# A change to a kernel

A Trainium2 kernel in raw Bass. Each change is traced through the code before it is run; then its result is given, and at the end why.

## The inputs

From the reference program:

~~~python
kernel_name = 'mk_gnn_ffn_d1_gnn_r8_c108a9'
~~~

The reference program's inputs, by name, type and shape:

~~~text
x: float32 [6250, 256]
src: int32 [206250]
dst: int32 [206250]
L0_gnn_W_heads: float32 [8, 64, 256]
L0_gnn_b_heads: float32 [8, 64]
L0_gnn_a_heads: float32 [8, 128]
L0_gnn_g_heads: float32 [8, 64]
L0_gnn_beta_heads: float32 [8, 64]
L0_gnn_W_out: float32 [256, 512]
L0_gnn_b_out: float32 [256]
L0_gnn_a_out: float32 [512]
L0_gnn_g_out: float32 [256]
L0_gnn_beta_out: float32 [256]
L0_ffn_router_w: float32 [8, 256]
L0_ffn_w1: float32 [8, 256, 256]
L0_ffn_b1: float32 [8, 256]
L0_ffn_w2: float32 [8, 256, 256]
L0_ffn_b2: float32 [8, 256]
~~~

## The kernel

This version passes the check below. Parts that the changes do not touch are left out, as marked.

~~~python
import concourse.bass as bass
from concourse import mybir
from contextlib import ExitStack
FP32 = mybir.dt.float32
BF16 = mybir.dt.bfloat16
FP16 = mybir.dt.float16
I32 = mybir.dt.int32
U16 = mybir.dt.uint16
U32 = mybir.dt.uint32
ALU = mybir.AluOpType
ACT = mybir.ActivationFunctionType
AX = mybir.AxisListType
P = 128
NODES = 6250
FEAT = 256
HEADS = 8
HDIM = 64
HD = HEADS * HDIM
EDGES = 206250
# ... lines 20 to 22 left out
BLOCKS = -(-NODES // P)
LAST = NODES - (BLOCKS - 1) * P
CHUNK_BLOCKS = 7
CHUNKS = BLOCKS // CHUNK_BLOCKS
assert CHUNKS * CHUNK_BLOCKS == BLOCKS
EP = max(p for p in range(1, P + 1) if EDGES % p == 0)
ECOLS = EDGES // EP
PARTS = 6
PCOLS = ECOLS // PARTS
assert PARTS * PCOLS == ECOLS
PART_TILES = (EP * PCOLS + 2 * (P - 1) * BLOCKS) // P
GROUP = 4
RING = 6
STEPS = -(-((EDGES + P * BLOCKS) // P) // GROUP) * GROUP
# ... lines 37 to 40 left out
NOWHERES = 4
# ... lines 42 to 47 left out
class Chain:
    def __init__(self, eng, sem, base=0):
        self.eng, self.sem, self.base, self.n = eng, sem, base, 0
    def mark(self, ins):
        ins.then_inc(self.sem, 1)
        self.n += 1
    def wait(self):
        self.eng.wait_ge(self.sem, self.base + self.n)
def hold(eng, sem, value, scratch):
    eng.wait_ge(sem, value)
    eng.sem_inc(scratch, 1)
def column(ap, width):
    return ap.unsqueeze(2).to_broadcast([ap.shape[0], ap.shape[1], width])
def middle(ap, count):
    return ap.unsqueeze(1).to_broadcast([ap.shape[0], count, ap.shape[1]])
class Stage:
    def __init__(self, nc, ctx, sems, name):
        self.nc, self.ctx, self.sems, self.name = nc, ctx, sems, name
    def sb(self, name, shape, dt=FP32):
        return self.ctx.enter_context(self.nc.sbuf_tensor(f"{self.name}_{name}", shape, dt))
    def ps(self, name, shape, dt=FP32):
        return self.ctx.enter_context(self.nc.psum_tensor(f"{self.name}_{name}", shape, dt))
    def sem(self, name):
        return self.sems.enter_context(self.nc.semaphore(f"{self.name}_{name}"))
# ... lines 72 to 74 left out
    st = Stage(nc, ctx, sems, "const")
    k = {
        "ident": st.sb("ident", [P, P]),
        "iota": st.sb("iota", [P, P]),
        "iota_p": st.sb("iota_p", [P, 1]),
        "eps": st.sb("eps", [P, 1]),
# ... lines 81 to 96 left out
def project_heads(nc, sems, k, x, w_heads, b_heads, a_heads, table1, s_src1):
    with ExitStack() as ctx:
        st = Stage(nc, ctx, sems, "proj")
        x_raw = st.sb("x_raw", [P, CHUNK_BLOCKS, FEAT])
        centred = st.sb("centred", [P, CHUNK_BLOCKS, FEAT])
        squares = st.sb("squares", [P, CHUNK_BLOCKS, FEAT])
        normed = st.sb("normed", [P, CHUNK_BLOCKS, FEAT])
        mean = st.sb("mean", [P, CHUNK_BLOCKS])
        spread = st.sb("spread", [P, CHUNK_BLOCKS])
# ... lines 106 to 111 left out
        b_row = st.sb("b_row", [P, HD])
        ba_row = st.sb("ba_row", [P, 2 * HEADS])
        normed_t = st.sb("normed_t", [P, 2, FEAT])
        rows = st.sb("rows", [P, 2, ROW1])
        ps_t = st.ps("ps_t", [P, 2, 512])
        ps_h = st.ps("ps_h", [P, 2, 512])
        ps_s = st.ps("ps_s", [P, 2, 512])
        w_loaded, b_loaded, a_zeroed, a_loaded = (st.sem(n) for n in ("w_loaded", "b_loaded", "a_zeroed", "a_loaded"))
        x_loaded, vec, is_centred, is_squared, std_ready = (
            st.sem(n) for n in ("x_loaded", "vec", "is_centred", "is_squared", "std_ready"))
        var_ready, is_normed, b_widened = st.sem("var_ready"), st.sem("is_normed"), st.sem("b_widened")
        w_turned, w_kept, wa_made, wa_kept = (st.sem(n) for n in ("w_turned", "w_kept", "wa_made", "wa_kept"))
        turned, turn_kept, products, rows_made = (st.sem(n) for n in ("turned", "turn_kept", "products", "rows_made"))
        pool_held = st.sem("pool_held")
        stored = [st.sem("stored0"), st.sem("stored1")]
        VEC = 3
# ... lines 128 to 150 left out
            def chunk(c):
                last = isinstance(c, int)
                for b in range(CHUNK_BLOCKS):
                    sp.wait_ge(rows_made, c * CHUNK_BLOCKS + b + 1)
                    n = LAST if last and b == CHUNK_BLOCKS - 1 else P
                    first = c * (CHUNK_BLOCKS * P) + b * P
                    at = slice(first, first + n) if last else bass.ds(first, n)
                    sp.dma_start(table1[at, :], rows[0:n, b % 2, :]).then_inc(stored[b % 2], 16)
# ... lines 159 to 181 left out
            def chunk(c):
                last = isinstance(c, int)
                seq = Chain(dve, vec, c * VEC)
                dve.wait_ge(x_loaded, 16 * (CHUNKS + 1) if last else c * 16 + 16)
                seq.mark(nc.vector.tensor_reduce(mean[:, :], x_raw[:, :, :], AX.X, ALU.add))
                seq.wait()
                seq.mark(nc.vector.tensor_scalar(mean[:, :], mean[:, :], 1.0 / FEAT, None, ALU.mult))
                seq.wait()
                nc.vector.tensor_tensor(centred[:, :, :], x_raw[:, :, :], column(mean[:, :], FEAT),
                                        ALU.subtract).then_inc(is_centred, 1)
                dve.wait_ge(is_squared, c + 1)
                nc.vector.tensor_reduce(spread[:, :], squares[:, :, :], AX.X, ALU.add).then_inc(var_ready, 1)
                dve.wait_ge(std_ready, c + 1)
                seq.mark(nc.vector.reciprocal(spread[:, :], spread[:, :]))
                seq.wait()
                nc.vector.tensor_tensor(normed[:, :, :], centred[:, :, :], column(spread[:, :], FEAT),
                                        ALU.mult).then_inc(is_normed, 1)
                for b in range(CHUNK_BLOCKS):
                    g = c * CHUNK_BLOCKS + b
                    dve.wait_ge(products, g + 1)
                    use = c * (4 if b % 2 == 0 else 3) + b // 2
                    dve.wait_ge(stored[b % 2], use * 16 + 16)
                    nc.vector.tensor_tensor(rows[:, b % 2, 0:HD], ps_h[:, b % 2, :], b_row[:, :], ALU.add)
                    nc.vector.tensor_tensor(rows[:, b % 2, HD:ROW1], ps_s[:, b % 2, HEADS:2 * HEADS],
                                            ba_row[:, HEADS:2 * HEADS], ALU.add)
                    at = g if last else bass.ds(g, 1)
                    out = s_src1[:, at, :] if last else s_src1[:, at, :].rearrange("p o h -> p (o h)")
                    nc.vector.tensor_tensor(out, ps_s[:, b % 2, 0:HEADS], ba_row[:, 0:HEADS],
                                            ALU.add).then_inc(rows_made, 1)
                assert seq.n == VEC
# ... lines 212 to 221 left out
            def chunk(c):
                act.wait_ge(is_centred, c + 1)
                nc.scalar.activation(squares[:, :, :], centred[:, :, :], ACT.Square).then_inc(is_squared, 1)
                act.wait_ge(var_ready, c + 1)
                nc.scalar.activation(spread[:, :], spread[:, :], ACT.Sqrt, bias=k["eps"][:, :],
                                     scale=1.0 / FEAT).then_inc(std_ready, 1)
                for b in range(CHUNK_BLOCKS):
                    g = c * CHUNK_BLOCKS + b
                    act.wait_ge(turned, g + 1)
                    nc.scalar.activation(normed_t[:, b % 2, :], ps_t[:, b % 2, 0:FEAT], ACT.Copy).then_inc(turn_kept, 1)
            both(act, chunk)
        @block.tensor
        def _(pe):
# ... lines 235 to 237 left out
                    ins = nc.tensor.transpose(ps_h[:, f, q * P:(q + 1) * P], w_rows[:, q, f * P:(f + 1) * P], k["ident"][:, :])
# ... lines 239 to 251 left out
            def chunk(c):
                pe.wait_ge(is_normed, c + 1)
                def turn(b):
                    for f in range(FEAT // P):
                        ins = nc.tensor.transpose(ps_t[:, b % 2, f * P:(f + 1) * P], normed[:, b, f * P:(f + 1) * P],
                                                  k["ident"][:, :])
                    ins.then_inc(turned, 1)
                turn(0)
                for b in range(CHUNK_BLOCKS):
                    g = c * CHUNK_BLOCKS + b
                    pe.wait_ge(turn_kept, g + 1)
                    if b >= 2:
                        pe.wait_ge(rows_made, g - 1)
                    if b + 1 < CHUNK_BLOCKS:
                        turn(b + 1)
                    for f in range(FEAT // P):
                        nc.tensor.matmul(ps_h[:, b % 2, :], normed_t[:, b % 2, f * P:(f + 1) * P], w_t[:, f, :],
                                         start=f == 0, stop=f == FEAT // P - 1)
                    for f in range(FEAT // P):
                        ins = nc.tensor.matmul(ps_s[:, b % 2, 0:2 * HEADS], normed_t[:, b % 2, f * P:(f + 1) * P],
                                               wa[:, f, :], start=f == 0, stop=f == FEAT // P - 1)
                    ins.then_inc(products, 1)
            both(pe, chunk)
def sort_edges(nc, sems, k, src, dst, node_of, local_of, step_info):
    with ExitStack() as ctx:
        st = Stage(nc, ctx, sems, "sort")
# ... lines 278 to 283 left out
        low, high = st.sb("low", [EP, ECOLS]), st.sb("high", [EP, ECOLS])
        place = st.sb("place", [EP, PARTS, PCOLS])
        lane, tile = (src_i[:, n * PCOLS:(n + 1) * PCOLS].bitcast(FP32) for n in range(2))
# ... lines 287 to 290 left out
        before = st.sb("before", [P, P])
# ... lines 292 to 307 left out
        done = st.sb("done", [P, 1])
# ... lines 309 to 317 left out
        count_tiles_h = st.sb("count_tiles_h", [EP, PART_TILES], FP16)
        lanes_h = st.sb("lanes_h", [EP, P], FP16)
# ... lines 320 to 325 stand in the diff
        packed = st.sb("packed", [P, PART_TILES])
        TB = -(-PART_TILES // P)
# ... lines 328 to 331 left out
        def later(row, rows, dt):
            at = member_all[:, row * 2 * STEPS:(row + rows) * 2 * STEPS]
            return at.bitcast(dt).rearrange("p (r s) -> p r s", r=rows)
# ... lines 335 to 337 left out
        nowhere = goes_to[0:1, 0, :]
        block_row = st.sb("block_row", [1, STEPS + 2])
# ... lines 340 to 347 stand in the diff
        ps_r = [ps_b[:, 0, :], ps_b[:, 1, :], ps_c[:, 0, :], ps_c[:, 1, :]]
        block = st.block()
        @block.sync
        def _(sp):
            sp.dma_start(src_i[:, :], src.rearrange("(p t) -> p t", p=EP)).then_inc(s["loaded"], 16)
            sp.dma_start(dst_i[:, :], dst.rearrange("(p t) -> p t", p=EP)).then_inc(s["loaded"], 16)
        @block.gpsimd
        def _(pool):
# ... lines 356 to 386 left out
        def _(dve):
            seq = Chain(dve, s["vec"])
            dve.wait_ge(s["shaped"], 2)
            nc.vector.tensor_copy(before_b[:, :], before[0:EP, :]).then_inc(s["cast"], 1)
            nc.vector.tensor_tensor(row_of[:, :, :], column(k["ident"][:, 0:BLOCKS], P), column(k["ident"][:, 64:64 + BLOCKS], P),
                                    ALU.add).then_inc(s["cast"], 1)
# ... lines 393 to 456 left out
                    nc.vector.tensor_scalar(mask[:, slot, :], key[:, cols], which, None, ALU.is_equal).then_inc(s["masked"], 1)
# ... lines 458 to 486 left out
            for part in range(PARTS):
# ... lines 488 to 492 left out
                seq.mark(nc.vector.tensor_copy(lane[:, :], scratch_i[:, 0:PCOLS]))
                seq.mark(nc.vector.tensor_copy(tile[:, :], place_i[:, :]))
                seq.wait()
                with dve.Fori(0, PCOLS // COLUMNS) as i:
                    for j in range(COLUMNS):
                        n = i * COLUMNS + j
                        slot = j % SLOTS
# ... lines 500 to 509 stand in the diff
                if part:
                    dve.wait_ge(s["packed_turned"], part * TB)
                nc.vector.scalar_tensor_tensor(packed[:, :], high_sb[:, :], float(DST_LOW), ps_a[:, part % 2, 0:PART_TILES],
                                               ALU.mult, ALU.add).then_inc(s["packed_made"], 1)
                nc.vector.tensor_scalar(reached[:, :], count_tiles[:, 0:PART_TILES], first_tile[:, part:part + 1], None,
                                        ALU.is_ge).then_inc(s["reach_made"], 1)
                dve.wait_ge(s["step_known"], part + 1)
# ... lines 517 to 576 left out
        def _(act):
            nc.scalar.activation(block_row[:, :], k["iota"][0:1, 0:1].to_broadcast([1, STEPS + 2]), ACT.Copy, bias=-1.0)\
                .then_inc(s["row_cleared"], 1)
            for part in range(PARTS):
                act.wait_ge(s["numbered"], part + 1)
                nc.scalar.activation(total[:, :], ps_d[:, 0, 0:PCOLS], ACT.Copy).then_inc(s["totals_out"], 1)
            act.wait_ge(s["step_made"], 1)
            act.wait_ge(s["row_cleared"], 1)
            for h, ps in enumerate((ps_c, ps_d)):
                nc.scalar.activation(block_row[:, 1 + 2 * h * QUARTER:1 + 2 * (h + 1) * QUARTER]
# ... lines 587 to 592 stand in the diff
                nc.scalar.activation(high_sb[:, :], ps_b[:, part % 2, 0:PART_TILES], ACT.Copy).then_inc(s["high_out"], 1)
                for t in range(TB):
                    w = min(P, PART_TILES - t * P)
                    act.wait_ge(s["packed_turned"], part * TB + t + 1)
                    nc.scalar.activation(packed_t[0:w, part, t, :], ps_c[0:w, (part * TB + t) % 2, 0:P], ACT.Copy)\
                        .then_inc(s["turn_out"], 1)
        @block.tensor
        def _(pe):
            pe.sem_inc(s["slot_used"], SLOTS)
# ... lines 602 to 604 left out
            for part in range(PARTS):
# ... lines 606 to 608 left out
                def count(b, turn):
                    hold(pe, s["is_member"], turn + 1, s["held_pe"])
                    off = b * PCOLS
                    here = member[:, off:off + PCOLS] if isinstance(b, int) else member[:, bass.ds(off, PCOLS)]
# ... lines 613 to 626 left out
                def rank(b, slot, turn):
                    hold(pe, s["rank_used"], turn + 1, s["held_pe"])
                    off = b * PCOLS
                    here = member[:, off:off + PCOLS] if isinstance(b, int) else member[:, bass.ds(off, PCOLS)]
# ... lines 631 to 648 left out
            for part in range(PARTS):
                if part >= 2:
                    pe.wait_ge(s["packed_made"], part - 1)
                    pe.wait_ge(s["high_out"], part - 1)
                both_numbers = [ps[:, part % 2, 0:PART_TILES] for ps in (ps_a, ps_b)]
                for ps in both_numbers:
                    nc.tensor.matmul(ps, zeros_h[:, 0:P], zeros_h[:, :], start=True, stop=False)
                with pe.Fori(0, PCOLS // COLUMNS) as i:
# ... lines 657 to 662 stand in the diff
                for ps in both_numbers:
                    ins = nc.tensor.matmul(ps, zeros_h[:, 0:P], zeros_h[:, :], start=False, stop=True)
                ins.then_inc(s["swept"], 1)
                pe.wait_ge(s["packed_made"], part + 1)
                if part == 0:
                    pe.wait_ge(s["block_known"], 2)
# ... lines 669 to 673 left out
                    nc.tensor.transpose(ps_c[0:w, n % 2, 0:P], packed[:, t * P:t * P + w], k["ident"][:, :])\
# ... lines 675 to 691 left out
def aggregate(nc, sems, k, name, table, row, width, heads, s_src, node_of, local_of, step_info, sums_of, loads=()):
    with ExitStack() as ctx:
        st = Stage(nc, ctx, sems, name)
        rows = st.sb("rows", [P, RING, GROUP, row])
# ... lines 696 to 722 left out
        def _(sp):
# ... lines 724 to 728 left out
        def _(pool):
# ... lines 730 to 814 left out
        def _(pe):
# ... lines 816 to 819 left out
            def turn(g, u):
# ... lines 821 to 824 left out
                    ins = nc.tensor.transpose(ps_t[:, j, :], hot[:, u, j, :], k["ident"][:, :])
                ins.then_inc(s["turned"], 1)
            def load_blocks(g):
                _, blocks = nc.values_load_multi_w_load_instructions(
# ... lines 829 to 839 left out
            def load_step(step):
                _, banks_of = nc.values_load_multi_w_load_instructions(
# ... lines 842 to 847 left out
            def body(g, r, u):
                for j in range(GROUP):
                    step = g * GROUP + j
# ... lines 851 to 864 left out
def project_out(nc, sems, k, sums1, g_heads, beta_heads, w_out, b_out, a_out, table2, s_src2):
    with ExitStack() as ctx:
        st = Stage(nc, ctx, sems, "mid")
        NORMS = CHUNK_BLOCKS * HEADS
        WIDE = CHUNK_BLOCKS * HD
        OUT = FEAT + 2
# ... lines 871 to 876 stand in the diff
        w_t = st.sb("w_t", [P, KQ, OUT])
        a_cols = st.sb("a_cols", [P, RQ, 2])
        b_col = st.sb("b_col", [P, RQ])
        b_wide = st.sb("b_wide", [P, RQ, P])
        b_row = st.sb("b_row", [P, OUT])
        turned_sb = st.sb("turned_sb", [P, 2, HD])
        rows = st.sb("rows", [P, 2, ROW2])
# ... lines 884 to 898 stand in the diff
            return ap.rearrange("p (b f) -> p b f", f=HD)
        @block.sync
        def _(sp):
# ... lines 902 to 913 left out
            def chunk(c):
                last = isinstance(c, int)
                for b in range(CHUNK_BLOCKS):
                    sp.wait_ge(s["rows_made"], c * CHUNK_BLOCKS + b + 1)
                    n = LAST if last and b == CHUNK_BLOCKS - 1 else P
                    first = c * (CHUNK_BLOCKS * P) + b * P
                    at = slice(first, first + n) if last else bass.ds(first, n)
                    sp.dma_start(table2[at, :], rows[0:n, b % 2, :]).then_inc(stored[b % 2], 16)
            both(sp, chunk)
            for half, uses in ((0, CHUNKS * 4), (1, CHUNKS * 3)):
                sp.wait_ge(stored[half], 16 * (uses + 1))
        @block.gpsimd
# ... lines 926 to 937 stand in the diff
            nc.vector.memset(rows[:, :, :], 0.0).then_inc(s["b_widened"], 1)
# ... lines 939 to 980 stand in the diff
            for q in range(KQ):
                act.wait_ge(s["w_turned"], 1)
                nc.scalar.activation(w_t[:, q, 0:FEAT], (ps_t, ps_h)[q // 2][:, q % 2, 0:FEAT], ACT.Copy).then_inc(s["w_kept"], 1)
            act.wait_ge(s["wa_made"], 1)
# ... lines 985 to 1001 stand in the diff
            pe.wait_ge(s["w_loaded"], 48)
            for q in range(KQ):
                for r in range(RQ):
                    ins = nc.tensor.transpose((ps_t, ps_h)[q // 2][:, q % 2, r * P:(r + 1) * P], w_rows[:, r, q * P:(q + 1) * P],
                                              k["ident"][:, :])
            ins.then_inc(s["w_turned"], 1)
# ... lines 1008 to 1011 left out
            pe.wait_ge(s["b_widened"], 2)
            for r in range(RQ):
                ins = nc.tensor.matmul(ps_w[:, 1, 0:2], b_wide[:, r, :], a_cols[:, r, :], start=r == 0, stop=r == RQ - 1)
            ins.then_inc(s["wa_made"], 1)
# ... lines 1016 to 1026 stand in the diff
                    g = c * CHUNK_BLOCKS + b
                    pe.wait_ge(s["turn_kept"], g + 1)
                    if b >= 2:
                        pe.wait_ge(s["rows_made"], g - 1)
                    if b + 1 < CHUNK_BLOCKS:
                        turn(b + 1)
                    for q in range(KQ):
                        ins = nc.tensor.matmul(ps_h[:, b % 2, 0:OUT], turned_sb[:, b % 2, q * P:(q + 1) * P], w_t[:, q, :],
                                               start=q == 0, stop=q == KQ - 1)
                    ins.then_inc(s["products"], 1)
            both(pe, chunk)
def experts(nc, sems, k, sums2, x, g_out, beta_out, router_w, w1_sb, b1, w2_sb, b2, out):
    with ExitStack() as ctx:
        st = Stage(nc, ctx, sems, "moe")
        B = CHUNK_BLOCKS
        KQ = FEAT // P
        TOKENS = B * P
        HALF = TOKENS // 2
        WIDE = B * FEAT
        first = st.sb("first", [P, WIDE])
        work = st.sb("work", [P, WIDE])
        tokens = st.sb("tokens", [P, WIDE])
        result = st.sb("result", [P, WIDE])
        x_raw = st.sb("x_raw", [P, WIDE])
        tokens_t = st.sb("tokens_t", [P, KQ, TOKENS])
        hidden = st.sb("hidden", [P, 2, KQ, TOKENS])
        mean, spread = st.sb("mean", [P, B]), st.sb("spread", [P, B])
        g_row, beta_row = st.sb("g_row", [P, FEAT]), st.sb("beta_row", [P, FEAT])
# ... lines 1055 to 1064 left out
        combine = st.sb("combine", [P, B, EXPERTS])
        combine_t = st.sb("combine_t", [EXPERTS, TOKENS])
        ps_h = st.ps("ps_h", [P, 4, 512])
# ... lines 1068 to 1078 stand in the diff
                chunk(c)
            chunk(CHUNKS - 1)
        def by_block(ap):
            return ap.rearrange("p (b f) -> p b f", f=FEAT)
        @block.sync
        def _(sp):
            sp.dma_start(router_rows[:, :], router_w).then_inc(s["loaded"], 16)
            sp.dma_start(g_row[:, :], g_out.partition_broadcast(P)).then_inc(s["loaded"], 16)
# ... lines 1087 to 1103 left out
        def _(pool):
            def load(c, rows_of_last):
                at, full = c * TOKENS, (B - 1) * P
# ... lines 1107 to 1126 left out
            pool.wait_ge(s["is_centred"], 2 * (CHUNKS - 1))
            load(CHUNKS - 1, LAST)
            affine(CHUNKS - 1)
        @block.vector
        def _(dve):
            def normalise(seq, raw, c, turn):
# ... lines 1133 to 1163 stand in the diff
                seq.wait()
                nc.vector.tensor_tensor(probs[:, :, :], l3, column(share[:, :], EXPERTS), ALU.subtract).then_inc(s["reduced"], 1)
                dve.wait_ge(s["is_prob"], c + 1)
                seq.mark(nc.vector.tensor_reduce(share[:, :], probs[:, :, :], AX.X, ALU.add))
                seq.wait()
                seq.mark(nc.vector.reciprocal(share[:, :], share[:, :]))
# ... lines 1170 to 1198 left out
                for e in range(-1, EXPERTS):
                    for b in range(B):
                        n = (e + 1) * B + b
                        dve.wait_ge(s["sums_made"], c * ((EXPERTS + 1) * B) + (n + 1))
                        here = result[:, b * FEAT:(b + 1) * FEAT]
                        if e < 0:
                            ins = nc.vector.tensor_tensor(here, ps_y[:, n % 2, 0:FEAT], here, ALU.add)
                        else:
                            if b == 0:
                                dve.wait_ge(s["sums_used"], c * ((EXPERTS + 1) * B) + n)
# ... lines 1209 to 1219 stand in the diff
            act.wait_ge(s["router_turned"], 1)
# ... lines 1221 to 1237 stand in the diff
                    span = 4 if half == 0 else B - 4
                    nc.scalar.activation(tokens_t[:, kq, half * 4 * P:(half * 4 + span) * P], ps_h[:, q, 0:span * P], ACT.Copy)\
                        .then_inc(s["turn_kept"], 1)
                act.wait_ge(s["reduced"], c + 1)
                nc.scalar.activation(probs[:, :, :], probs[:, :, :], ACT.Exp).then_inc(s["is_prob"], 1)
                act.wait_ge(s["combine_turned"], c * 2 + 1)
                nc.scalar.activation(combine_t[:, 0:4 * P], ps_t[0:EXPERTS, :], ACT.Copy).then_inc(s["combine_kept"], 1)
                act.wait_ge(s["combine_turned"], c * 2 + 2)
                nc.scalar.activation(combine_t[:, 4 * P:TOKENS], ps_t[0:EXPERTS, 0:TOKENS - 4 * P], ACT.Copy)\
                    .then_inc(s["combine_kept"], 1)
                for e in range(EXPERTS):
                    for n in range(4):
                        half, unit = n // 2, n % 2
                        act.wait_ge(s["hidden_made"], c * (4 * EXPERTS) + (4 * e + n + 1))
                        if e >= 2 and n == 0:
# ... lines 1253 to 1258 stand in the diff
            pe.wait_ge(s["loaded"], 48)
            for q in range(KQ):
                ins = nc.tensor.transpose(ps_t[:, q * EXPERTS:(q + 1) * EXPERTS], router_rows[:, q * P:(q + 1) * P],
                                          k["ident"][0:EXPERTS, 0:EXPERTS])
            ins.then_inc(s["router_turned"], 1)
            pe.wait_ge(s["router_kept"], 1)
            pe.wait_ge(s["b_loaded"], 48)
            def chunk(c):
                pe.wait_ge(s["is_normed"], c * 2 + 2)
                for q in range(KQ * 2):
                    half, kq = q // KQ, q % KQ
                    for b in range(4 if half == 0 else B - 4):
                        at = (half * 4 + b) * FEAT + kq * P
                        ins = nc.tensor.transpose(ps_h[:, q, b * P:(b + 1) * P], tokens[:, at:at + P], k["ident"][:, :])
# ... lines 1273 to 1295 left out
                        ins = nc.tensor.transpose(ps_t[0:EXPERTS, b * P:(b + 1) * P], combine[:, half * 4 + b, :], k["ident"][:, :])
# ... lines 1297 to 1317 left out
def build(nc, t):
    with ExitStack() as ctx, ExitStack() as sems:
# ... lines 1320 to 1325 left out
        s_src2 = shared.sb("s_src2", [P, BLOCKS])
# ... lines 1327 to 1333 left out
            sums1 = heads.enter_context(nc.sbuf_tensor("sums1", [P, (BLOCKS + NOWHERES) * HD], FP32))
# ... lines 1335 to 1339 left out
        sums2 = late.sb("sums2", [P, (BLOCKS + NOWHERES) * FEAT])
# ... lines 1341 to 1359 left out
~~~

## The check

Each version is built for the chip and then run in the instruction-level simulator with its race detector on. The run must end, and the outputs must be finite and agree with the reference within bounds. A version can fail by a data race, a semaphore race, a deadlock, NaN or inf, wrong values, a read of memory that it has not written, or a refusal by the build. The simulator fills memory that was never written with NaN and refuses most reads of bytes that still belong to an earlier tile. The race detector takes semaphore waits and drains, with what follows from them, as order. Queue order serves between TensorE's matmuls and transposes, except in the row-tile case below; on another engine it does not order a compute instruction's write after an earlier compute instruction's read, whatever the distance. It also counts as data races, when nothing orders them, two engines on one PSUM bank and 32-partition quadrant, reads included; two matmuls from different row tiles of one tiling mode into one bank and quadrant; and two Pool instructions in which different Q7 cores both read or both write the same 16 partitions, the cores being counted from each operand's start partition. A wait on an engine's compute instruction covers its earlier compute instructions. Most reads of SBUF or PSUM bytes last written under another tensor's name are refused, padding included.

## Change 1, to the kernel above

~~~diff
--- before.py
+++ after.py
@@ -320,6 +320,10 @@
         SLOTS = 5
         COLUMNS = 25
         assert PCOLS % COLUMNS == 0 and COLUMNS % SLOTS == 0
+        PER_TURN = COLUMNS // SLOTS * 2
+        SCALED_PART = PCOLS // SLOTS * 2
+        SCALED = (1, 3)
+        plain_lane = st.sb("plain_lane", [EP, len(SCALED), P], FP16)
         by_lane = st.sb("by_lane", [EP, SLOTS, 2, P], FP16)
         by_tile = st.sb("by_tile", [EP, SLOTS, PART_TILES], FP16)
         high_sb = st.sb("high_sb", [P, PART_TILES])
@@ -340,8 +344,8 @@
         bank_i, row_tmp = final_i[0:1, :], count_tiles[0:1, :]
         bank_row = part_i[0:1, :].bitcast(FP32)
         names = ("loaded zeroed shaped vec is_member counted totals_out placed_start ranked rank_used prefixed "
-                 "numbered slot_made slot_used swept high_out packed_made packed_turned turn_out reach_made step_made "
-                 "step_known route_made route_used block_known row_cleared cast masked held held_pe")
+                 "numbered lane_made scaled slot_made slot_used swept high_out packed_made packed_turned turn_out reach_made step_made "
+                 "step_known route_made route_used block_known row_cleared cast masked held held_pe held_act")
         s = {n: st.sem(n) for n in names.split()}
         ps_a, ps_b = st.ps("ps_a", [P, 2, 512]), st.ps("ps_b", [P, 2, 512])
         ps_c, ps_d = st.ps("ps_c", [P, 2, 512]), st.ps("ps_d", [P, 2, 512])
@@ -500,10 +504,14 @@
                         at = bass.ds(n, 1)
                         value_at = bass.ds(n + part * PCOLS, 1)
                         dve.wait_ge(s["slot_used"], n + part * PCOLS + 1)
-                        nc.vector.tensor_scalar(by_lane[:, slot, 0, :], lanes_h[:, :], lane[:, at], low[:, value_at],
-                                                ALU.is_equal, ALU.mult)
-                        nc.vector.tensor_scalar(by_lane[:, slot, 1, :], lanes_h[:, :], lane[:, at], high[:, value_at],
-                                                ALU.is_equal, ALU.mult)
+                        if slot in SCALED:
+                            nc.vector.tensor_scalar(plain_lane[:, SCALED.index(slot), :], lanes_h[:, :], lane[:, at], None,
+                                                    ALU.is_equal).then_inc(s["lane_made"], 1)
+                        else:
+                            nc.vector.tensor_scalar(by_lane[:, slot, 0, :], lanes_h[:, :], lane[:, at], low[:, value_at],
+                                                    ALU.is_equal, ALU.mult)
+                            nc.vector.tensor_scalar(by_lane[:, slot, 1, :], lanes_h[:, :], lane[:, at], high[:, value_at],
+                                                    ALU.is_equal, ALU.mult)
                         nc.vector.tensor_scalar(by_tile[:, slot, :], count_tiles_h[:, :], tile[:, at], None, ALU.is_equal)\
                             .then_inc(s["slot_made"], 1)
                 dve.wait_ge(s["high_out"], part + 1)
@@ -587,6 +595,16 @@
                                      .rearrange("p (q t) -> p q t", q=2), ps[0:1, :, 0:QUARTER], ACT.Copy)\
                     .then_inc(s["block_known"], 1)
             for part in range(PARTS):
+                with act.Fori(0, PCOLS // COLUMNS) as i:
+                    for j in range(COLUMNS):
+                        if j % SLOTS in SCALED:
+                            here, slot = SCALED.index(j % SLOTS), j % SLOTS
+                            n = j // SLOTS * len(SCALED) + here
+                            hold(act, s["lane_made"], i * PER_TURN + (part * SCALED_PART + n + 1), s["held_act"])
+                            value_at = bass.ds(i * COLUMNS + (part * PCOLS + j), 1)
+                            nc.scalar.activation(by_lane[:, slot, 0, :], plain_lane[:, here, :], ACT.Copy, scale=low[:, value_at])
+                            nc.scalar.activation(by_lane[:, slot, 1, :], plain_lane[:, here, :], ACT.Copy,
+                                                 scale=high[:, value_at]).then_inc(s["scaled"], 1)
                 act.wait_ge(s["swept"], part + 1)
                 if part:
                     act.wait_ge(s["packed_made"], part)
@@ -657,6 +675,9 @@
                     for j in range(COLUMNS):
                         slot = j % SLOTS
                         pe.wait_ge(s["slot_made"], i * COLUMNS + (part * PCOLS + j + 1))
+                        if slot in SCALED:
+                            pe.wait_ge(s["scaled"], i * PER_TURN + (part * SCALED_PART + j // SLOTS * len(SCALED)
+                                                                    + SCALED.index(slot) + 1))
                         for number, ps in enumerate(both_numbers):
                             ins = nc.tensor.matmul(ps, by_lane[:, slot, number, :], by_tile[:, slot, :], start=False, stop=False)
                         ins.then_inc(s["slot_used"], 1)
@@ -871,6 +892,7 @@
         RQ, KQ = FEAT // P, HD // P
         centred = st.sb("centred", [P, WIDE])
         normed = st.sb("normed", [P, WIDE])
+        elu = st.sb("elu", [P, WIDE])
         mean, spread = st.sb("mean", [P, NORMS]), st.sb("spread", [P, NORMS])
         g_row, beta_row = st.sb("g_row", [P, HD]), st.sb("beta_row", [P, HD])
         w_rows = st.sb("w_rows", [P, RQ, HD])
@@ -884,15 +906,19 @@
         ps_t, ps_h = st.ps("ps_t", [P, 2, HD]), st.ps("ps_h", [P, 2, 512])
         ps_w = st.ps("ps_w", [P, 2, 512])
         names = ("w_loaded b_loaded g_loaded vec pool_seq is_centred is_squared var_ready std_ready is_normed is_affine "
-                 "is_negative is_exp is_elu b_widened w_turned w_kept wa_made wa_kept turned turn_kept products rows_made")
+                 "is_exp is_elu b_widened w_turned w_kept wa_made wa_kept turned turn_kept products rows_made")
         s = {n: st.sem(n) for n in names.split()}
         stored = [st.sem("stored0"), st.sem("stored1")]
-        VEC = 5
+        VEC = 8
+        SPLIT = (CHUNK_BLOCKS + 1) // 2
+        PARTS_OF = ((0, SPLIT), (SPLIT, CHUNK_BLOCKS))
         block = st.block()
         def both(eng, chunk):
             with eng.Fori(0, CHUNKS - 1) as c:
                 chunk(c)
             chunk(CHUNKS - 1)
+        def part_of(ap, part, width=HD):
+            return ap[:, PARTS_OF[part][0] * width:PARTS_OF[part][1] * width]
         def by_norm(ap):
             return ap.rearrange("p (n d) -> p n d", d=HDIM)
         def by_block(ap):
@@ -926,12 +952,13 @@
         def _(pool):
             pool.wait_ge(s["g_loaded"], 32)
             def chunk(c):
-                pool.wait_ge(s["is_normed"], c + 1)
-                nc.gpsimd.tensor_tensor(by_block(normed[:, :]), by_block(normed[:, :]), middle(g_row[:, :], CHUNK_BLOCKS),
-                                        ALU.mult).then_inc(s["pool_seq"], 1)
-                pool.wait_ge(s["pool_seq"], c + 1)
-                nc.gpsimd.tensor_tensor(by_block(normed[:, :]), by_block(normed[:, :]), middle(beta_row[:, :], CHUNK_BLOCKS),
-                                        ALU.add).then_inc(s["is_affine"], 1)
+                for part, (start, end) in enumerate(PARTS_OF):
+                    here = by_block(part_of(normed, part))
+                    pool.wait_ge(s["is_normed"], c * 2 + (part + 1))
+                    nc.gpsimd.tensor_tensor(here, here, middle(g_row[:, :], end - start), ALU.mult).then_inc(s["pool_seq"], 1)
+                    pool.wait_ge(s["pool_seq"], c * 2 + (part + 1))
+                    nc.gpsimd.tensor_tensor(here, here, middle(beta_row[:, :], end - start), ALU.add)\
+                        .then_inc(s["is_affine"], 1)
             both(pool, chunk)
         @block.vector
         def _(dve):
@@ -939,42 +966,58 @@
             dve.wait_ge(s["b_loaded"], 32)
             nc.vector.tensor_copy(b_wide[:, :, :], column(b_col[:, :], P)).then_inc(s["b_widened"], 1)
             dve.wait_ge(s["wa_kept"], KQ + 1)
+            def rows_of(c, b):
+                g = c * CHUNK_BLOCKS + b
+                dve.wait_ge(s["products"], g + 1)
+                dve.wait_ge(stored[b % 2], (c * (4 if b % 2 == 0 else 3) + b // 2) * 16 + 16)
+                nc.vector.tensor_tensor(rows[:, b % 2, 0:FEAT + 1], ps_h[:, b % 2, 0:FEAT + 1], b_row[:, 0:FEAT + 1], ALU.add)
+                at = slice(g, g + 1) if isinstance(g, int) else bass.ds(g, 1)
+                nc.vector.tensor_tensor(s_src2[:, at], ps_h[:, b % 2, FEAT + 1:OUT], b_row[:, FEAT + 1:OUT], ALU.add)\
+                    .then_inc(s["rows_made"], 1)
+            def normalise(c, before=None):
+                seq = Chain(dve, s["vec"], c * VEC)
+                sums = []
+                for part, (start, end) in enumerate(PARTS_OF):
+                    off, size = c * WIDE + start * HD, (end - start) * HD
+                    sums.append(by_norm(sums1[:, off:off + size] if isinstance(c, int) else sums1[:, bass.ds(off, size)]))
+                    seq.mark(nc.vector.tensor_reduce(part_of(mean, part, HEADS), sums[part], AX.X, ALU.add))
+                    seq.wait()
+                    seq.mark(nc.vector.tensor_scalar(part_of(mean, part, HEADS), part_of(mean, part, HEADS), 1.0 / HDIM, None,
+                                                     ALU.mult))
+                    seq.wait()
+                    nc.vector.tensor_tensor(by_norm(part_of(centred, part)), sums[part],
+                                            column(part_of(mean, part, HEADS), HDIM), ALU.subtract).then_inc(s["is_centred"], 1)
+                for part in range(2):
+                    if before is not None:
+                        rows_of(before, part)
+                    dve.wait_ge(s["is_squared"], c * 2 + (part + 1))
+                    nc.vector.tensor_reduce(part_of(spread, part, HEADS), by_norm(part_of(normed, part)), AX.X, ALU.add)\
+                        .then_inc(s["var_ready"], 1)
+                for part in range(2):
+                    if before is not None:
+                        rows_of(before, 2 + part)
+                    dve.wait_ge(s["std_ready"], c * 2 + (part + 1))
+                    seq.mark(nc.vector.reciprocal(part_of(spread, part, HEADS), part_of(spread, part, HEADS)))
+                    seq.wait()
+                    nc.vector.tensor_tensor(by_norm(part_of(normed, part)), by_norm(part_of(centred, part)),
+                                            column(part_of(spread, part, HEADS), HDIM), ALU.mult).then_inc(s["is_normed"], 1)
+                return seq
+            def make_elu(c, seq):
+                for part in range(2):
+                    dve.wait_ge(s["is_exp"], c * 2 + (part + 1))
+                    seq.mark(nc.vector.tensor_scalar(part_of(centred, part), part_of(centred, part), 1.0, -1.0, ALU.min, ALU.add))
+                    seq.wait()
+                    nc.vector.scalar_tensor_tensor(part_of(elu, part), part_of(normed, part), 0.0, part_of(centred, part),
+                                                   ALU.max, ALU.add).then_inc(s["is_elu"], 1)
+                assert seq.n == VEC
+            make_elu(0, normalise(0))
             def chunk(c):
                 last = isinstance(c, int)
-                seq = Chain(dve, s["vec"], c * VEC)
-                off = c * WIDE
-                raw = by_norm(sums1[:, off:off + WIDE] if last else sums1[:, bass.ds(off, WIDE)])
-                seq.mark(nc.vector.tensor_reduce(mean[:, :], raw, AX.X, ALU.add))
-                seq.wait()
-                seq.mark(nc.vector.tensor_scalar(mean[:, :], mean[:, :], 1.0 / HDIM, None, ALU.mult))
-                seq.wait()
-                nc.vector.tensor_tensor(by_norm(centred[:, :]), raw, column(mean[:, :], HDIM), ALU.subtract)\
-                    .then_inc(s["is_centred"], 1)
-                dve.wait_ge(s["is_squared"], c + 1)
-                nc.vector.tensor_reduce(spread[:, :], by_norm(normed[:, :]), AX.X, ALU.add).then_inc(s["var_ready"], 1)
-                dve.wait_ge(s["std_ready"], c + 1)
-                seq.mark(nc.vector.reciprocal(spread[:, :], spread[:, :]))
-                seq.wait()
-                nc.vector.tensor_tensor(by_norm(normed[:, :]), by_norm(centred[:, :]), column(spread[:, :], HDIM), ALU.mult)\
-                    .then_inc(s["is_normed"], 1)
-                dve.wait_ge(s["is_affine"], c + 1)
-                nc.vector.tensor_scalar(centred[:, :], normed[:, :], 0.0, None, ALU.min).then_inc(s["is_negative"], 1)
-                dve.wait_ge(s["is_exp"], c + 1)
-                seq.mark(nc.vector.scalar_tensor_tensor(normed[:, :], normed[:, :], 0.0, centred[:, :], ALU.max, ALU.add))
-                seq.wait()
-                nc.vector.tensor_scalar(normed[:, :], normed[:, :], -1.0, None, ALU.add).then_inc(s["is_elu"], 1)
-                for b in range(CHUNK_BLOCKS):
-                    g = c * CHUNK_BLOCKS + b
-                    dve.wait_ge(s["products"], g + 1)
-                    dve.wait_ge(stored[b % 2], (c * (4 if b % 2 == 0 else 3) + b // 2) * 16 + 16)
-                    nc.vector.tensor_tensor(rows[:, b % 2, 0:FEAT + 1], ps_h[:, b % 2, 0:FEAT + 1], b_row[:, 0:FEAT + 1], ALU.add)
-                    at = slice(g, g + 1) if last else bass.ds(g, 1)
-                    nc.vector.tensor_tensor(s_src2[:, at], ps_h[:, b % 2, FEAT + 1:OUT], b_row[:, FEAT + 1:OUT], ALU.add)\
-                        .then_inc(s["rows_made"], 1)
-                assert seq.n <= VEC
-                while seq.n < VEC:
-                    seq.n += 1
-                    dve.sem_inc(s["vec"], 1)
+                seq = None if last else normalise(c + 1, c)
+                for b in range(0 if last else 4, CHUNK_BLOCKS):
+                    rows_of(c, b)
+                if not last:
+                    make_elu(c + 1, seq)
             both(dve, chunk)
         @block.scalar
         def _(act):
@@ -985,17 +1028,28 @@
             for q in range(KQ):
                 nc.scalar.activation(w_t[:, q, FEAT:OUT], ps_w[:, 0, 2 * q:2 * q + 2], ACT.Copy).then_inc(s["wa_kept"], 1)
             nc.scalar.activation(b_row[:, FEAT:OUT], ps_w[:, 1, 0:2], ACT.Copy).then_inc(s["wa_kept"], 1)
+            def square(c, part):
+                act.wait_ge(s["is_centred"], c * 2 + (part + 1))
+                nc.scalar.activation(part_of(normed, part), part_of(centred, part), ACT.Square).then_inc(s["is_squared"], 1)
+            def spread_of(c, part):
+                act.wait_ge(s["var_ready"], c * 2 + (part + 1))
+                nc.scalar.activation(part_of(spread, part, HEADS), part_of(spread, part, HEADS), ACT.Sqrt, bias=k["eps"][:, :],
+                                     scale=1.0 / HDIM).then_inc(s["std_ready"], 1)
+            def exp_of(c, part):
+                act.wait_ge(s["is_affine"], c * 2 + (part + 1))
+                nc.scalar.activation(part_of(centred, part), part_of(normed, part), ACT.Exp).then_inc(s["is_exp"], 1)
+            for step in (square, spread_of, exp_of):
+                for part in range(2):
+                    step(0, part)
             def chunk(c):
-                act.wait_ge(s["is_centred"], c + 1)
-                nc.scalar.activation(normed[:, :], centred[:, :], ACT.Square).then_inc(s["is_squared"], 1)
-                act.wait_ge(s["var_ready"], c + 1)
-                nc.scalar.activation(spread[:, :], spread[:, :], ACT.Sqrt, bias=k["eps"][:, :], scale=1.0 / HDIM)\
-                    .then_inc(s["std_ready"], 1)
-                act.wait_ge(s["is_negative"], c + 1)
-                nc.scalar.activation(centred[:, :], centred[:, :], ACT.Exp).then_inc(s["is_exp"], 1)
+                between = {0: ((square, 0),), 1: ((square, 1),), 2: ((spread_of, 0),), 4: ((spread_of, 1),),
+                           6: ((exp_of, 0), (exp_of, 1))}
                 for b in range(CHUNK_BLOCKS):
                     act.wait_ge(s["turned"], c * CHUNK_BLOCKS + b + 1)
                     nc.scalar.activation(turned_sb[:, b % 2, :], ps_t[:, b % 2, :], ACT.Copy).then_inc(s["turn_kept"], 1)
+                    if not isinstance(c, int):
+                        for step, part in between.get(b, ()):
+                            step(c + 1, part)
             both(act, chunk)
         @block.tensor
         def _(pe):
@@ -1016,11 +1070,12 @@
             pe.wait_ge(s["w_kept"], KQ)
             pe.wait_ge(s["wa_kept"], KQ + 1)
             def chunk(c):
-                pe.wait_ge(s["is_elu"], c + 1)
                 def turn(b):
+                    if b in (0, SPLIT):
+                        pe.wait_ge(s["is_elu"], c * 2 + (1 if b == 0 else 2))
                     for q in range(KQ):
                         ins = nc.tensor.transpose(ps_t[:, b % 2, q * P:(q + 1) * P],
-                                                  normed[:, b * HD + q * P:b * HD + (q + 1) * P], k["ident"][:, :])
+                                                  elu[:, b * HD + q * P:b * HD + (q + 1) * P], k["ident"][:, :])
                     ins.then_inc(s["turned"], 1)
                 turn(0)
                 for b in range(CHUNK_BLOCKS):
@@ -1068,11 +1123,13 @@
         ps_y = st.ps("ps_y", [P, 2, 512])
         ps_t = st.ps("ps_t", [P, 512])
         ps_l = st.ps("ps_l", [P, 512])
-        names = ("loaded x_loaded b_loaded vec is_centred is_squared var_ready std_ready is_normed "
+        names = ("loaded x_loaded b_loaded vec vec_front is_centred is_squared var_ready std_ready is_normed "
                  "is_affine pool_seq is_negative is_exp is_token turned turn_kept logits reduced is_prob combined combine_turned "
                  "combine_kept router_turned router_kept hidden_made hidden_kept sums_made sums_used finished stored held")
         s = {n: st.sem(n) for n in names.split()}
-        VEC = 60
+        VEC, VEC_FRONT = 60, 8
+        FRONT = (3, 6, 20, 27, 36, 46, 48, 50, 56, 60)
+        SQUARE_1, SPREAD_1, EXP, SQUARE_2, SPREAD_2 = 1, 3, 6, 7, 7
         block = st.block()
         def both(eng, chunk):
             with eng.Fori(0, CHUNKS - 1) as c:
@@ -1133,31 +1190,41 @@
                 seq.mark(nc.vector.tensor_reduce(mean[:, :], raw, AX.X, ALU.add))
                 seq.wait()
                 seq.mark(nc.vector.tensor_scalar(mean[:, :], mean[:, :], 1.0 / FEAT, None, ALU.mult))
+                yield
                 seq.wait()
                 nc.vector.tensor_tensor(by_block(work[:, :]), raw, column(mean[:, :], FEAT), ALU.subtract)\
                     .then_inc(s["is_centred"], 1)
+                yield
                 dve.wait_ge(s["is_squared"], c * 2 + turn)
                 nc.vector.tensor_reduce(spread[:, :], by_block(tokens[:, :]), AX.X, ALU.add).then_inc(s["var_ready"], 1)
+                yield
                 dve.wait_ge(s["std_ready"], c * 2 + turn)
                 seq.mark(nc.vector.reciprocal(spread[:, :], spread[:, :]))
                 seq.wait()
                 nc.vector.tensor_tensor(by_block(tokens[:, :]), by_block(work[:, :]), column(spread[:, :], FEAT), ALU.mult)\
                     .then_inc(s["is_normed"], 1)
+                yield
+            def front(c):
+                seq = Chain(dve, s["vec_front"], c * VEC_FRONT)
+                off = c * WIDE
+                raw = by_block(sums2[:, off:off + WIDE] if isinstance(c, int) else sums2[:, bass.ds(off, WIDE)])
+                yield from normalise(seq, raw, c, 1)
+                dve.wait_ge(s["is_affine"], c + 1)
+                nc.vector.tensor_scalar(work[:, :], tokens[:, :], 0.0, None, ALU.min).then_inc(s["is_negative"], 1)
+                yield
+                dve.wait_ge(s["is_exp"], c + 1)
+                seq.mark(nc.vector.scalar_tensor_tensor(first[:, :], tokens[:, :], 0.0, work[:, :], ALU.max, ALU.add))
+                seq.wait()
+                dve.wait_ge(s["x_loaded"], c * 32 + 32)
+                seq.mark(nc.vector.scalar_tensor_tensor(first[:, :], first[:, :], -1.0, x_raw[:, :], ALU.add, ALU.add))
+                yield
+                seq.wait()
+                yield from normalise(seq, by_block(first[:, :]), c, 2)
+                assert seq.n == VEC_FRONT
             def chunk(c):
                 last = isinstance(c, int)
                 seq = Chain(dve, s["vec"], c * VEC)
-                off = c * WIDE
-                raw = by_block(sums2[:, off:off + WIDE] if last else sums2[:, bass.ds(off, WIDE)])
-                normalise(seq, raw, c, 1)
-                dve.wait_ge(s["is_affine"], c + 1)
-                nc.vector.tensor_scalar(work[:, :], tokens[:, :], 0.0, None, ALU.min).then_inc(s["is_negative"], 1)
-                dve.wait_ge(s["is_exp"], c + 1)
-                seq.mark(nc.vector.scalar_tensor_tensor(first[:, :], tokens[:, :], 0.0, work[:, :], ALU.max, ALU.add))
-                seq.wait()
-                dve.wait_ge(s["x_loaded"], c * 32 + 32)
-                seq.mark(nc.vector.scalar_tensor_tensor(first[:, :], first[:, :], -1.0, x_raw[:, :], ALU.add, ALU.add))
-                seq.wait()
-                normalise(seq, by_block(first[:, :]), c, 2)
+                next_front = None if last else front(c + 1)
                 dve.wait_ge(s["logits"], c + 1)
                 l3 = ps_l[:, 0:B * EXPERTS].rearrange("p (b e) -> p b e", e=EXPERTS)
                 seq.mark(nc.vector.tensor_reduce(share[:, :], l3, AX.X, ALU.max))
@@ -1209,11 +1276,17 @@
                             ins = nc.vector.scalar_tensor_tensor(here, ps_y[:, n % 2, 0:FEAT], combine[:, b, e:e + 1], here,
                                                                  ALU.mult, ALU.add)
                         ins.then_inc(s["sums_used"], 1)
+                        if not last and n in FRONT:
+                            next(next_front)
                 dve.wait_ge(s["sums_used"], (c + 1) * ((EXPERTS + 1) * B))
                 dve.sem_inc(s["finished"], 1)
                 assert seq.n <= VEC
                 dve.sem_inc(s["vec"], VEC - seq.n)
+                if not last:
+                    assert next(next_front, "all done") == "all done"
             dve.sem_inc(s["stored"], 16)
+            for _ in front(0):
+                pass
             both(dve, chunk)
         @block.scalar
         def _(act):
@@ -1221,17 +1294,22 @@
             nc.scalar.activation(router_t[:, :, :], ps_t[:, 0:KQ * EXPERTS].rearrange("p (q e) -> p q e", q=KQ), ACT.Copy)\
                 .then_inc(s["router_kept"], 1)
             act.wait_ge(s["b_loaded"], 48)
-            def chunk(c):
-                def spread_of(turn):
-                    act.wait_ge(s["is_centred"], c * 2 + turn)
-                    nc.scalar.activation(tokens[:, :], work[:, :], ACT.Square).then_inc(s["is_squared"], 1)
-                    act.wait_ge(s["var_ready"], c * 2 + turn)
-                    nc.scalar.activation(spread[:, :], spread[:, :], ACT.Sqrt, bias=k["eps"][:, :], scale=1.0 / FEAT)\
-                        .then_inc(s["std_ready"], 1)
-                spread_of(1)
+            def square(c, turn):
+                act.wait_ge(s["is_centred"], c * 2 + turn)
+                nc.scalar.activation(tokens[:, :], work[:, :], ACT.Square).then_inc(s["is_squared"], 1)
+            def spread_of(c, turn):
+                act.wait_ge(s["var_ready"], c * 2 + turn)
+                nc.scalar.activation(spread[:, :], spread[:, :], ACT.Sqrt, bias=k["eps"][:, :], scale=1.0 / FEAT)\
+                    .then_inc(s["std_ready"], 1)
+            def exp_of(c):
                 act.wait_ge(s["is_negative"], c + 1)
                 nc.scalar.activation(work[:, :], work[:, :], ACT.Exp).then_inc(s["is_exp"], 1)
-                spread_of(2)
+            square(0, 1)
+            spread_of(0, 1)
+            exp_of(0)
+            square(0, 2)
+            spread_of(0, 2)
+            def chunk(c):
                 for q in range(KQ * 2):
                     act.wait_ge(s["turned"], c * (KQ * 2) + (q + 1))
                     half, kq = q // KQ, q % KQ
@@ -1253,6 +1331,17 @@
                             act.wait_ge(s["sums_made"], c * ((EXPERTS + 1) * B) + e * B)
                         nc.scalar.activation(hidden[:, e % 2, unit, half * HALF:(half + 1) * HALF], ps_h[:, n, 0:HALF], ACT.Gelu,
                                              bias=b1_col[:, e, unit:unit + 1]).then_inc(s["hidden_kept"], 1)
+                    if not isinstance(c, int):
+                        if e == SQUARE_1:
+                            square(c + 1, 1)
+                        if e == SPREAD_1:
+                            spread_of(c + 1, 1)
+                        if e == EXP:
+                            exp_of(c + 1)
+                        if e == SQUARE_2:
+                            square(c + 1, 2)
+                        if e == SPREAD_2:
+                            spread_of(c + 1, 2)
             both(act, chunk)
         @block.tensor
         def _(pe):
~~~

### Trace

**Step 1. The hunks in order.**
- sort constants: PER_TURN, SCALED_PART, SCALED, and a new SBUF tensor `plain_lane` [EP,2,128] FP16.
- sort names: semaphores `lane_made`, `scaled`, `held_act`.
- sort DVE: slots 1 and 3 write `plain_lane` instead of `by_lane`.
- sort ACT: a new Fori that scales `plain_lane` into `by_lane`.
- sort PE: an extra wait on `scaled`.
- project_out: new buffer `elu`, `is_negative` gone, VEC 8, two parts (0,4) and (4,7), with normalisation of c+1 interleaved into chunk c on DVE and ACT. Pool works by part, and PE turns `elu`.
- experts: `vec_front`, FRONT, ACT positions by expert. `normalise` is now a generator, `front(c+1)` runs inside chunk c, and `front(0)` runs before it.

**Step 2. Sort numbers.** 206250 = 2·3·5^5·11, so EP = 125, ECOLS = 1650, PCOLS = 275. The loop makes 11 trips of 25 columns. PER_TURN = 10 and SCALED_PART = 110 = 11·10. In a trip j = 1 gives n = 0 and `lane_made` 1; j = 3 gives 2; j = 6 gives 3; j = 23 gives 4·2+1+1 = 10. The PE formula gives the same numbers. The last is part 5: 100+550+10 = 660, the total of increments.

**Step 3. Can `plain_lane` or `by_lane` be overwritten early?** For column 6, DVE waits `slot_used` ≥ 7, which is the initial 5 plus two columns, so PE has used columns 0 and 1. PE used column 1 only after `scaled` ≥ 1, set on ACT's second activation. ACT's read of `plain_lane` is therefore finished. ACT's write of `by_lane[:, 1]` follows `lane_made`, whose DVE instruction came after that `slot_used` wait. Both WARs are ordered. Writers of `low` and `high` are the unscaled path's earlier inputs; if DVE wrote them, `lane_made` covers them. The deciding lines are left out.

**Step 4. Does ACT reach the new loop in time?** It first waits `step_made`. PE waits `block_known` 2 only after sweep 0, before transposing into `ps_c`, so the matmuls feeding `block_row` lie in the omitted lines before the sweep loop. ACT then passes. In part p, ACT's `packed_turned` wait needs `packed_made`, which needs `high_out`, already issued. No cycle appears. ACT's scale is a [125,1] pointer operand and the output is fp16 SBUF, both legal: scale may be a per-partition pointer. The product 1·low rounds to fp16 as before.

**Step 5. project_out counts.** `normalise` marks 2+2 and then 1+1; `make_elu` marks 1+1: 8 = VEC. `mean` parts are columns 0:32 and 32:56. Offsets for c+1 = 6 end at 7·3584, inside `sums1`. ACT, Pool and PE all use c·2+part+1. The last chunk's normalisation runs in the final Fori trip, and ACT's `between` runs there too, so the static chunk needs neither. `rows_of` covers 0,1,2,3 inside `normalise` and 4..6 after it.

**Step 6. Do the interleaved waits close a cycle?** Chunk c:
- ACT after b=0 and b=1 needs `is_centred`, which DVE signals before any `rows_of`.
- PE b=2 needs rows 0; DVE gives it after products 0.
- ACT after b=2 needs `var_ready` part 0, which follows rows 0 and square 0.
- PE b=3 needs rows 1, then turn(4) lets ACT pass b=4; `var_ready` part 1 follows rows 1 and square 1.
- DVE takes rows 2, `std_ready` part 0 (ACT after b=2), rows 3 (PE b=3), `std_ready` part 1 (ACT after b=4, whose turn was made at PE b=3).
- ACT copies b=6 before exp, so rows 6 can finish, then `is_exp` is met by Pool's affine.
Every wait has an earlier source.

**Step 7. project_out overwrites.** Is `centred` overwritten while `make_elu` still reads it? The next reduce carries a mark and `seq.wait()` follows it, which covers the earlier DVE instructions. ACT's square into `normed` waits for the later `is_centred`, which covers the ELU read. ACT's Exp into `centred` waits `is_affine`, behind `is_normed`, so DVE's multiply has read it. `elu` is rewritten after rows 6, whose `products` wait covers PE's transposes. `ps_h` for b=0,1 of c+1 is written after `is_elu`, issued after rows 6 of c. `ps_t` bank 0 was last read by the b=6 copy, and PE waited its `turn_kept`.

**Step 8. Values and space.** min(exp(x),1)−1+max(x,0) is ELU. x is a normalised value over 64 elements, so at most about 8 before the affine, and exp stays finite for ordinary gains. `elu` costs 14336 B. The printed buffers plus `sums1` (108544 B) come to about 172 KB; the total with the shared tensors cannot be formed.

**Step 9. experts generator.** Yields: 4 in `normalise`, 1 after `is_negative`, 1 after the second `first`, 4 more: 10. FRONT has 10 entries, and the final `next` returns "all done". With 8 experts n reaches 62. The 8 marks equal VEC_FRONT. `vec` now holds fewer marks, and `VEC - seq.n` pads it after the full `sums_used` wait.

**Step 10. Deadlock between FRONT and ACT?**
- n=20 waits for square 1, issued by ACT after expert 1's hidden, while its `is_centred` came at n=6.
- n=27 waits for spread 1, after ACT's expert 3, which needs `sums_made` 21: met.
- n=46 waits for exp, after ACT's expert 6, which needs `sums_made` 42: met. If PE makes hidden 6 only after sums 48, it needs n=46 used for that bank. The `sums_used` increment on n=46 comes before `next`, so 47 and 48 can proceed.
- n=56 waits for square 2 after expert 7's hidden; n=60 waits for spread 2, fed by n=56.
PE's hidden order is omitted, but either usual order progresses.

**Step 11. Do early fronts destroy chunk c's data?** ACT's square 1 writes `tokens` after its waits on all `turned`, so PE's transposes are done, and after `is_centred`, which covers DVE's reads. `first` is rewritten at n=46. Who fills `result` is omitted; DVE adds onto it from n=0, so that fill must already be ordered. PE's next chunk may now start after n=60: `ps_h` banks were released by `hidden_kept` for expert 7's sums. Is `ps_y` written at n=0 while DVE reads n=62? Those sums need `combine_t`, made after DVE's next-chunk combine, which comes after the final `sums_used` wait. `ps_l` was read long before n=60. `combine` is protected by the same `sums_used` wait.

**Step 12. x_raw and Pool.** The printed tail waits `is_centred` 2·(CHUNKS−1) before `load`. With fronts early this comes sooner, after the `first` reads of `x_raw`, and DVE waits `x_loaded` c·32+32. Pool's affine for c+1 needs only `is_normed` as far as printed. Its middle lines are left out.

**Step 13. Weighing.** No printed line gives a fault. The riskiest new access is the rewrite of `tokens`/`first` inside chunk c, closed for the visible readers by the `turned` and `is_centred` waits. Next is DVE's n=46 wait, closed by `ins.then_inc(s["sums_used"], 1)` before `next`. The remaining risk is in omitted Pool and DVE lines. The forecast is that the version passes.

Verdict before the run: it passes the check (chance of passing: 80 in 100).

### Result

The version passed the check.

## Why change 1 passed

A near version deadlocked:

~~~text
DeadlockException: Deadlock detected!
simulate(): machine quiescent with 35 timeline(s) still parked — deadlock:
  core 0 I-15759: parked on SemWait { wait: SyncWait { sync_type: semaphore, id: 188, ant_name: Some("mid_is_normed"), wait_mode: sem_ge_reg, wait_value: None, wait_reg: Some("Pool_tmp_15756") }, receive_overhead_ns: 35 }
  core 0 I-15864: parked on SemWait { wait: SyncWait { sync_type: semaphore, id: 187, ant_name: Some("mid_std_ready"), wait_mode: sem_ge_reg, wait_value: None, wait_reg: Some("DVE_tmp_15855") }, receive_overhead_ns: 7 }
[cut]
~~~

From that version to this one (the hunks that bear on the fault; one other is left out):

~~~diff
--- before.py
+++ after.py
@@ -967,5 +967,13 @@
             nc.vector.tensor_copy(b_wide[:, :, :], column(b_col[:, :], P)).then_inc(s["b_widened"], 1)
             dve.wait_ge(s["wa_kept"], KQ + 1)
-            def normalise(c):
+            def rows_of(c, b):
+                g = c * CHUNK_BLOCKS + b
+                dve.wait_ge(s["products"], g + 1)
+                dve.wait_ge(stored[b % 2], (c * (4 if b % 2 == 0 else 3) + b // 2) * 16 + 16)
+                nc.vector.tensor_tensor(rows[:, b % 2, 0:FEAT + 1], ps_h[:, b % 2, 0:FEAT + 1], b_row[:, 0:FEAT + 1], ALU.add)
+                at = slice(g, g + 1) if isinstance(g, int) else bass.ds(g, 1)
+                nc.vector.tensor_tensor(s_src2[:, at], ps_h[:, b % 2, FEAT + 1:OUT], b_row[:, FEAT + 1:OUT], ALU.add)\
+                    .then_inc(s["rows_made"], 1)
+            def normalise(c, before=None):
                 seq = Chain(dve, s["vec"], c * VEC)
                 sums = []
@@ -981,8 +989,12 @@
                                             column(part_of(mean, part, HEADS), HDIM), ALU.subtract).then_inc(s["is_centred"], 1)
                 for part in range(2):
+                    if before is not None:
+                        rows_of(before, part)
                     dve.wait_ge(s["is_squared"], c * 2 + (part + 1))
                     nc.vector.tensor_reduce(part_of(spread, part, HEADS), by_norm(part_of(normed, part)), AX.X, ALU.add)\
                         .then_inc(s["var_ready"], 1)
                 for part in range(2):
+                    if before is not None:
+                        rows_of(before, 2 + part)
                     dve.wait_ge(s["std_ready"], c * 2 + (part + 1))
                     seq.mark(nc.vector.reciprocal(part_of(spread, part, HEADS), part_of(spread, part, HEADS)))
@@ -1002,13 +1014,7 @@
             def chunk(c):
                 last = isinstance(c, int)
-                seq = None if last else normalise(c + 1)
-                for b in range(CHUNK_BLOCKS):
-                    g = c * CHUNK_BLOCKS + b
-                    dve.wait_ge(s["products"], g + 1)
-                    dve.wait_ge(stored[b % 2], (c * (4 if b % 2 == 0 else 3) + b // 2) * 16 + 16)
-                    nc.vector.tensor_tensor(rows[:, b % 2, 0:FEAT + 1], ps_h[:, b % 2, 0:FEAT + 1], b_row[:, 0:FEAT + 1], ALU.add)
-                    at = slice(g, g + 1) if last else bass.ds(g, 1)
-                    nc.vector.tensor_tensor(s_src2[:, at], ps_h[:, b % 2, FEAT + 1:OUT], b_row[:, FEAT + 1:OUT], ALU.add)\
-                        .then_inc(s["rows_made"], 1)
+                seq = None if last else normalise(c + 1, c)
+                for b in range(0 if last else 4, CHUNK_BLOCKS):
+                    rows_of(c, b)
                 if not last:
                     make_elu(c + 1, seq)
~~~

The fragile place is `project_out`, where DVE normalises chunk c+1 inside chunk c. PE at b=2 executes `pe.wait_ge(s["rows_made"], g - 1)`, so it needs rows 0 of chunk c before `turn(3)`. ACT cannot copy b=3 without that turn. In the near version `normalise(c + 1)` ran whole before any rows. Its `between` is not printed; in this version `spread_of` part 1 stands after b=4, behind the copy of b=3. DVE waited for `std_ready` from ACT, ACT for `turned` from PE, PE for `rows_made` from DVE: a cycle.

The message shows DVE parked on `mid_std_ready` (I-15864) and Pool on `mid_is_normed` (I-15759). Pool is a follower. The PE and ACT members are likely, since the printed message is cut.

Here `rows_of(before, part)` precedes each `is_squared` wait and `rows_of(before, 2 + part)` each `std_ready` wait. Rows 0 and 1 release PE at b=2 and b=3, so `turn(4)` is made and ACT reaches `spread_of` part 1 after b=4. The `between` of this version alone would not do: part 1 after b=4 would still need rows 0 and rows 1 (that mix was not run).

The deciding rule comes from the code: each engine meets its waits in program order, and that wait graph must have no cycle.

On a chip. No chip run of this version is shown, and a pass in the simulator leaves that open.

The trace in hindsight. The forecast was right. Step 6 decided it: "PE b=2 needs rows 0; DVE gives it after products 0" and "PE b=3 needs rows 1" are the links that were cyclic in the near version, and `g - 1` recounts to rows 0 and rows 1. The sort counts (10 per trip, 660 in all), the 8 marks and the 10 yields also recount. 

Steps 3, 4, 10, 11 and 12 leaned on left-out lines: the writers of `low` and `high`, the `step_made` path, PE's order for hidden and sums, the fill of `result`, and Pool's loads. Steps 9 and 10 also assumed 8 experts. The pass settles these for the checker only. Step 13 ranked the experts' rewrites as riskiest and did not name the row waits in `project_out`.

To carry over. When one engine's work for the next chunk is moved among the current chunk's blocks, follow each new wait through the other engines' per-block waits. Check that the results freeing a double-buffered bank, here `rows_made`, are issued before any wait whose source lies behind them.
